# A change to a kernel

A Trainium2 kernel in raw Bass. Each change is traced through the code before it is run; then its result is given, and at the end why.

## The inputs

From the reference program:

~~~python
kernel_name = 'mk_gnn_ffn_d1_gnn_r8_1d9767'
~~~

The reference program's inputs, by name, type and shape:

~~~text
x: float32 [1250, 768]
src: int32 [40000]
dst: int32 [40000]
L0_gnn_W1: float32 [768, 768]
L0_gnn_a_src1: float32 [8, 96]
L0_gnn_a_dst1: float32 [8, 96]
L0_gnn_b1: float32 [768]
L0_gnn_W2: float32 [768, 768]
L0_gnn_a_src2: float32 [1, 768]
L0_gnn_a_dst2: float32 [1, 768]
L0_gnn_b2: float32 [768]
L0_ffn_phi: float32 [64, 16, 768]
L0_ffn_ln_g: float32 [64, 768]
L0_ffn_ln_b: float32 [64, 768]
L0_ffn_w1: float32 [64, 768, 1536]
L0_ffn_b1: float32 [64, 1536]
L0_ffn_w2: float32 [64, 1536, 768]
L0_ffn_b2: float32 [64, 768]
~~~

## The kernel

This version passes the check below. Parts that the changes do not touch are left out, as marked.

~~~python
from contextlib import ExitStack
import concourse.bass as bass
from concourse import mybir
from concourse.alu_op_type import AluOpType as ALU
F32 = mybir.dt.float32
BF16 = mybir.dt.bfloat16
F16 = mybir.dt.float16
U16 = mybir.dt.uint16
I32 = mybir.dt.int32
ACT = mybir.ActivationFunctionType
AX_X = mybir.AxisListType.X
RMAX = bass.bass_isa.ReduceOp.max
NODES = 1250
NP = 125
NT = NODES // NP
D = 768
KD = D // 128
HALF = D // 2
HEADS = 8
HC = D // HEADS
EDGES = 40000
NGROUP = 40
ECH = EDGES // NGROUP // NP
WIN = 50
NWIN = NODES // WIN
SLOPE = 0.2
NO_EDGE = -1e30
MAX_FLOOR = -1e20
EPS_LN = 1e-5
EPS_PHI = 1e-6
EPS_Z = 1e-16
NEXP = 64
PSLOT = 16
SLOTS = NEXP * PSLOT
ST = SLOTS // 128
GE = NEXP // ST
HID = 2 * D
KH = HID // 128
QUAD = 4
SUB = GE // QUAD
RING = 3
RW = QUAD * HID
USES = KD * SUB
PADDED = 3 * PSLOT
NPB = 3
class Chain:
    def __init__(self, eng, sem):
        self.eng, self.sem, self.n, self.base, self.turn = eng, sem, 0, 0, 0
    def step(self, ins):
        ins.then_inc(self.sem, 1)
        self.n += 1
        self.eng.wait_ge(self.sem, self.turn + self.base + self.n)
    def enter(self, i, per):
        self.start, self.per, self.turn = self.n, per, i * per
    def leave(self, count):
        assert self.n - self.start == self.per, (self.n - self.start, self.per)
        self.n, self.turn = self.start, 0
        if isinstance(count, int):
            self.n += count * self.per
        else:
            self.base = count * self.per
def gnn_ffn(nc, x, src, dst, W1, a_src1, a_dst1, b1, W2, a_src2, a_dst2, b2,
            phi, ln_g, ln_b, w1, fb1, w2, fb2, out):
    with ExitStack() as ctx:
        WORDS = 53200
        arena = ctx.enter_context(nc.sbuf_tensor("arena", [128, WORDS], F32))
        ps = ctx.enter_context(nc.psum_tensor("ps", [128, 8, 512], F32))
        def sem(name):
            return ctx.enter_context(nc.semaphore(name))
        def at(off, *shape, parts=128, dtype=F32):
            n = 1
            for s in shape:
                n *= s
            size = 2 if dtype in (BF16, F16, U16) else 4
            words = (n * size + 3) // 4
            assert off + words <= WORDS, (off, words)
            v = arena[0:parts, off:off + words]
            if dtype != F32:
                v = v.bitcast(dtype)
            v = v[:, 0:n]
            if len(shape) == 2:
                v = v.rearrange("p (a b) -> p a b", b=shape[1])
            elif len(shape) == 3:
                v = v.rearrange("p (a b c) -> p a b c", b=shape[1], c=shape[2])
            elif len(shape) == 4:
                v = v.rearrange("p (a b c d) -> p a b c d", b=shape[1], c=shape[2], d=shape[3])
            return v
        H1 = at(0, NT, HEADS, HC + 1, parts=NP)
        CNT_OFF = 7760
        CNT3 = at(CNT_OFF, NT, NODES + WIN, parts=NP, dtype=U16)
        ALS_OFF = CNT_OFF + 6500
        ALS = at(ALS_OFF, HEADS, NODES, parts=NP)
        ALS2 = at(ALS_OFF + 6200, NODES, parts=NP)
        E_OFF = ALS_OFF + 10000
        X = at(E_OFF, NT, D, parts=NP)
        H2 = at(E_OFF, NT, D + 1, parts=NP)
        F_OFF = E_OFF + 7690
        NEGC = at(F_OFF, NODES, parts=NP, dtype=BF16)
        NEGS = at(F_OFF + 625, NT, NODES, parts=NP, dtype=BF16)
        neg_dram = nc.dram_tensor("neg_dram", (NT, NP, NODES), BF16, kind="Internal").ap()
        G_OFF = F_OFF + 6875
        W1A = at(G_OFF, KD, 2, HALF + 8)
        W2A = at(G_OFF, KD, 2, HALF + 1)
        WK = G_OFF + 4704
        TR = [at(WK + 1250 * r, NODES, parts=NP) for r in range(4)]
        TS = [at(F_OFF + 1875 + 1250 * r, NODES, parts=NP) for r in range(2)]
        PR = [at(WK + 5000, NT, NP, parts=NP), at(F_OFF + 4375, NT, NP, parts=NP)]
# ... lines 108 to 110 left out
        SM = WK + 8536
        IDENT = at(SM, 128)
        ALD = at(SM + 128, NT, HEADS, parts=NP)
        ALD2 = at(SM + 208, NT, parts=NP)
        M0 = at(SM + 218, HEADS, parts=NP)
        TN = at(SM + 226, HEADS, parts=NP)
        NM = at(SM + 234, HEADS, parts=NP)
        NL = at(SM + 320, HEADS, parts=NP)
        ALU8 = at(SM + 328, NT, HEADS, parts=NP)
        ALU8B = at(SM + 408, NT, parts=NP)
        RZ = at(SM + 242, HEADS, parts=NP)
        ALSN = [at(SM + 250 + 8 * s, HEADS, parts=NP) for s in range(2)]
        MV = at(SM + 266, NT, 2, parts=NP)
# ... lines 124 to 126 left out
        STD = at(SM + 286, NT, parts=NP)
        RSTD = at(SM + 296, NT, parts=NP)
        XH = [at(WK + 768 * s, D, parts=NP) for s in range(2)]
        XT = [at(WK + 1536 + 750 * s, KD, NP) for s in range(2)]
        AVEC = [at(WK + 3036 + 768 * s, 2, HALF) for s in range(2)]
        BST = at(WK + 4600, NT, 2, 6, parts=NP)
        SRCI = at(F_OFF, NGROUP, ECH, parts=NP, dtype=I32)
        DSTI = at(F_OFF + 320, NGROUP, ECH, parts=NP, dtype=I32)
        SRCF = at(F_OFF + 640, NGROUP * ECH, parts=NP)
        DSTF = at(F_OFF + 960, NGROUP, ECH, parts=NP)
        TA = at(F_OFF + 1280, NGROUP * ECH, parts=NP)
        KEYB = at(F_OFF + 1600, NGROUP * ECH, parts=NP)
        KEYA = at(F_OFF + 1920, NGROUP, ECH, parts=NP)
        KEY = at(F_OFF + 2240, NGROUP, ECH, parts=NP)
        TD = at(F_OFF + 2560, NGROUP, ECH, parts=NP)
        MK = at(F_OFF + 2880, NGROUP, ECH, parts=NP)
        GST = at(F_OFF + 3200, 2, NGROUP, parts=NP)
        GAR = at(F_OFF + 3280, 2, NGROUP, parts=NP)
        SPAN = at(F_OFF + 3360, NGROUP, parts=NP)
        FLG = at(F_OFF + 3400, 2, parts=NP)
        D0 = at(F_OFF + 3404, NGROUP, parts=NP)
        D0I = at(F_OFF + 3444, NGROUP, parts=NP, dtype=I32)
        WPI = at(F_OFF + 3484, 1, parts=NP, dtype=I32)
        IOI = at(F_OFF + 3500, NT * WIN, parts=NP, dtype=I32)
        IOB = at(F_OFF + 4000, 128, parts=NP, dtype=F16)
        IOK = at(F_OFF + 4064, NT * WIN, parts=NP, dtype=F16)
        OHR = ECH
        KEYBH = at(F_OFF + 4320, NGROUP, ECH, parts=NP, dtype=F16)
        OB = [at(WK + 5000 + 512 * s, ECH, 128, parts=NP, dtype=F16) for s in range(2)]
        OK = [at(F_OFF + 4576 + 250 * r, NT * WIN, parts=NP, dtype=F16) for r in range(OHR)]
        CF = [at(WK + 1250 * r, NT, NP, parts=NP) for r in range(2)]
        AW = [at(768 * r, 2, HALF) for r in range(2)]
        AW2 = [at(E_OFF + D * r, 2, HALF) for r in range(4)]
        EL = at(F_OFF + 625, D, parts=NP)
        PHR = at(ALS_OFF, ST, D)
        B2R = at(WK + 7768, D, parts=NP)
        X2 = at(0, NT, D, parts=NP)
        CT_OFF = 7760
        CT = at(CT_OFF, ST, NODES)
        XH2_OFF = CT_OFF + 10000
        XH2 = at(XH2_OFF, NT, D + 1, parts=NP)
        L_OFF = XH2_OFF + 7690
        L = at(L_OFF, NT, SLOTS, parts=NP)
        PHT_OFF = XH2_OFF + RING * RW
        assert PHT_OFF >= L_OFF + NT * SLOTS
        PHT = at(PHT_OFF, KD, SLOTS)
        XGT = at(PHT_OFF, KD, SLOTS)
        CM_OFF = PHT_OFF + 6144
        CMB = at(CM_OFF, SLOTS, parts=NP)
        PRE_OFF = CM_OFF + 1024
        GT = at(PRE_OFF, KD, NEXP)
        BT = at(PRE_OFF + 1152, KD, NEXP)
        FB1T = at(PRE_OFF + 384, KH, NEXP)
        FW = PRE_OFF + 1536
        XC = [at(FW + 768 * s, D, parts=NP) for s in range(2)]
        XCT = [at(FW + 1536 + 750 * s, KD, NP) for s in range(2)]
        XSW = at(FW, D)
        LC = [at(FW + 3040, SLOTS, parts=NP), at(FW + 5988, SLOTS, parts=NP)]
        CC = [at(FW + 4064, SLOTS, parts=NP), at(CM_OFF, SLOTS, parts=NP)]
        DIAG = at(FW + 3040, ST, 128)
        DC = [at(FW + 1536, NT, 128, parts=NP), at(FW + 2816, NT, 128, parts=NP)]
        SM2 = FW + 5088
        assert SM2 + 900 + SLOTS <= SM, (SM2, SM)
        CMX = at(SM2, ST, NT)
        CMN = at(SM2 + 80, ST)
        ONES = at(SM2 + 230, 128)
        NRM = at(SM2 + 360, KD, PSLOT)
        NRR = at(SM2 + 456, KD, PSLOT)
        RM = [at(SM2 + 580 + s, 1, parts=NP) for s in range(2)]
        RS = [at(SM2 + 582 + s, 1, parts=NP) for s in range(2)]
        RI = [at(SM2 + 584 + s, 1, parts=NP) for s in range(2)]
        CSI = at(SM2 + 555, 1)
        SST = at(SM2 + 556, 2, 6)
        SMV = at(SM2 + 568, 2)
        SSD = at(SM2 + 570, 1)
        SRD = at(SM2 + 571, 1)
        SQ = [at(FW, SLOTS), at(FW + 1024, SLOTS)]
        LDP = [at(FW + 2048, D, parts=NEXP), at(FW + 2816, D, parts=NEXP)]
        LDB = at(L_OFF, HID, parts=NEXP)
        RG = [at(XH2_OFF + RW * (RING - 1 - s), QUAD, HID) for s in range(RING)]
        assert XH2_OFF + RW * (RING - 1) >= L_OFF
        CTC = at(CM_OFF, NODES)
        XGS = at(FW - 128, KD, QUAD, PADDED)
        HTS = at(FW + 1024, KH, QUAD, PADDED)
        HS = at(FW + 3328, HID)
        HB = at(FW + 4864, KH, 128)
        YS = at(SM + 128, D)
# ... lines 214 to 216 left out
        def PST(k, n, bank):
            v = ps[:, bank:min(bank + 3, 8), :].rearrange("p a (b n) -> p (a b) n", n=128)
            return v[:, k:k + n, 0:NP]
        def PSW(bank, n, width=128):
            return ps[:, bank:bank + 2, :].rearrange("p a (b n) -> p (a b) n", n=128)[:, 0:n, 0:width]
        def pairs(v, k):
            return v.rearrange("p (c n j) -> p c j n", j=2, n=128)[:, k // 2, k % 2, :]
        def w1_done(g):
            return RING + USES if isinstance(g, int) and g == 0 else g * (2 * USES) + RING
        def w2_done(g):
            return RING + 2 * ST * USES if isinstance(g, int) and g == ST - 1 else g * (2 * USES) + (RING + 3 * USES)
# ... lines 228 to 231 left out
        dve_c = sem("dve_c"); count_c = sem("count_c"); attend_c = sem("attend_c"); act_c = sem("act_c"); pool_c = sem("pool_c")
        span_ready = sem("span_ready"); span_all = sem("span_all"); windows_ready = sem("windows_ready")
        aw_ready = sem("aw_ready"); aw2_ready = sem("aw2_ready"); wa_ready = sem("wa_ready"); h1_ones = sem("h1_ones")
        var_ready = sem("var_ready"); std_ready = sem("std_ready")
        xhat_ready = sem("xhat_ready"); xT_psum = sem("xT_psum"); xT_ready = sem("xT_ready")
        h1_psum = sem("h1_psum"); h1_stored = sem("h1_stored"); als_psum = sem("als_psum"); als_stored = sem("als_stored")
        onehot_ready = sem("onehot_ready"); chunk_counted = sem("chunk_counted"); group_added = sem("group_added"); cnt_done = sem("cnt_done"); keys_known = sem("keys_known"); slot_taken = sem("slot_taken")
        cnt_tile = sem("cnt_tile"); cntT_psum = sem("cntT_psum"); neg_ready = sem("neg_ready")
        neg_in = sem("neg_in"); neg_saved = sem("neg_saved"); upper_ready = sem("upper_ready"); summed = sem("summed"); ald_scaled = sem("ald_scaled"); masked = sem("masked"); shift_ready = sem("shift_ready")
        e_ready = sem("e_ready"); eT_psum = sem("eT_psum"); p_ready = sem("p_ready"); o_psum = sem("o_psum")
        rows_done = sem("rows_done")
        elu_in = sem("elu_in"); elu_exp = sem("elu_exp"); o1_ready = sem("o1_ready")
        o_free = sem("o_free"); o1T_psum = sem("o1T_psum"); o1T_ready = sem("o1T_ready"); h2_psum = sem("h2_psum"); h2_stored = sem("h2_stored")
# ... lines 245 to 267 left out
        def _(sp):
            for v, a in ((SRCI, src), (DSTI, dst)):
                sp.dma_start(v, a.rearrange("(g p j) -> p g j", p=NP, j=ECH)).then_inc(edges_in, 16)
            for v, a in zip(AVEC, (a_src1, a_dst1)):
                sp.dma_start(v.rearrange("p f c -> p (f c)"), a.rearrange("h c -> (h c)")[None, :].to_broadcast([128, D])).then_inc(avec_in, 16)
            for k in range(KD):
                sp.dma_start(W1A[:, k, :, 0:HALF], W1[128 * k:128 * k + 128, :].rearrange("p (f c) -> p f c", f=2)).then_inc(w1_in, 16)
            for i in range(NT):
                sp.dma_start(X[:, i, :], x[NP * i:NP * i + NP, :]).then_inc(x_in, 16)
            sp.dma_start(B1R, b1[None, :].to_broadcast([NP, D])).then_inc(b1row_in, 16)
            sp.wait_ge(h1_psum, NT)
            for k in range(KD):
                sp.dma_start(W2A[:, k, :, 0:HALF], W2[128 * k:128 * k + 128, :].rearrange("p (f c) -> p f c", f=2)).then_inc(w2_in, 16)
            for v, a in zip(AVEC, (a_src2, a_dst2)):
                sp.dma_start(v.rearrange("p f c -> p (f c)"), a[0:1, :].to_broadcast([128, D])).then_inc(avec2_in, 16)
            with sp.Fori(0, NT // 2) as t:
                for s in range(2):
# ... lines 285 to 296 left out
            sp.wait_ge(o1_ready, NT + 1)
            sp.dma_start(B2R, b2[None, :].to_broadcast([NP, D])).then_inc(b2row_in, 16)
            with sp.Fori(1, NT) as i:
                sp.wait_ge(masked2, i)
# ... lines 301 to 319 left out
            def fetch_b2(g):
                sp.wait_ge(ys_ready, g + 1)
                for e in range(GE):
                    sp.dma_start(B2G[PSLOT * e:PSLOT * e + PSLOT, :], fb2[bass.ds(g * GE + e, 1), :].to_broadcast([PSLOT, D])).then_inc(b2g_in, 16)
            fetch(w1, 0, 0)
            with sp.Fori(0, ST - 1) as t:
# ... lines 326 to 336 left out
        def _(pool):
# ... lines 338 to 348 left out
            for k in range(KD):
                for q in range(2):
                    if k:
                        pool.wait_ge(wa_ready, 2 * k + q - 1)
                    g.tensor_tensor(AW[q], W1A[:, k, :, 0:HALF], AVEC[q], ALU.mult).then_inc(aw_ready, 1)
            pool.wait_ge(wa_ready, 2 * KD)
            g.memset(H1[:, :, :, HC:HC + 1], 1.0).then_inc(h1_ones, 1)
# ... lines 356 to 358 left out
            for k in range(KD):
                for q in range(2):
                    n = 2 * k + q
                    if n >= len(AW2):
                        pool.wait_ge(wa2_ready, n - len(AW2) + 1)
                    g.tensor_tensor(AW2[n % len(AW2)], W2A[:, k, :, 0:HALF], AVEC[q], ALU.mult).then_inc(aw2_ready, 1)
            pool.sem_inc(summed, 2)
            with pool.Fori(0, NT) as i:
# ... lines 367 to 372 left out
            def leaky2(i, s):
                pool.wait_ge(upper2_ready, i + 1)
                g.tensor_tensor(TR[s], TR[s], TS[s], ALU.add).then_inc(summed2, 1)
# ... lines 376 to 393 left out
            def keep_x(i, s):
                pool.wait_ge(xc_ready, i + 1)
                g.tensor_copy(XH2[:, bass.ds(i, 1), 0:D].rearrange("p o d -> p (o d)"), XC[s]).then_inc(xh2_stored, 1)
            def keep_l(i, s):
                pool.wait_ge(lc_ready, i + 3)
                g.tensor_copy(L[:, bass.ds(i, 1), :].rearrange("p o d -> p (o d)"), LC[s]).then_inc(l_stored, 1)
# ... lines 400 to 411 left out
            def spaced(i):
                for b in range(SUB):
                    g.tensor_copy(XGS[:, :, :, 2 * PSLOT * b:2 * PSLOT * b + PSLOT],
                                  XGT[:, :, bass.ds(i * 128, 128)].rearrange("p k (q b r) -> p k q b r", b=SUB, r=PSLOT)[:, :, :, b, :]).then_inc(xgs_ready, 1)
            def weights(i):
                g.tensor_copy(CTC, CT[:, bass.ds(i, 1), :].rearrange("p o n -> p (o n)")).then_inc(ctc_ready, 1)
# ... lines 418 to 429 left out
        def _(act):
# ... lines 431 to 447 left out
                    a.copy(ALD[:, bass.ds(t * 2 + s, 1), :].rearrange("p o h -> p (o h)"), ps[0:NP, 5 + 2 * s, HALF:HALF + 8])
                    a.copy(ALSN[s], ps[0:NP, 4 + 2 * s, HALF:HALF + 8]).then_inc(h1_stored, 1)
                for s in range(2):
                    act.wait_ge(als_psum, t * 2 + (s + 1))
                    a.copy(ALS[:, :, bass.ds((t * 2 + s) * NP, NP)],
                           ps[0:NP, 2 * s:2 * s + 2, :].rearrange("p a (b n) -> p (a b) n", n=128)[:, :, 0:NP]).then_inc(als_stored, 1)
            for k in range(KD):
                for q in range(2):
                    n = 2 * k + q
                    act.wait_ge(aw2_ready, n + 1)
                    w = AW2[n % len(AW2)]
                    a.activation(w, w, ACT.Identity, accum_out=W2A[:, k, q, HALF:HALF + 1]).then_inc(wa2_ready, 1)
            act.wait_ge(cnt_done, 1)
            with act.Fori(0, NT // 2) as t:
                for s in range(2):
                    act.wait_ge(cntT_psum, t * 2 + 1)
                    a.copy(CF[s], CNT3[:, :, bass.ds((t * 2 + s) * NP, NP)]).then_inc(cnt_tile, 1)
            act.wait_ge(ald_scaled, 1)
            act.wait_ge(neg_saved, 16 * NT)
            def upper(i, h):
                act.wait_ge(masked, i * HEADS + (h + 1) + 1)
                act.wait_ge(summed, i * HEADS + (h + 1))
                a.activation(TS[h % 2], TR[h % 4], ACT.Relu, scale=(1 - SLOPE) / SLOPE,
                             bias=ALU8[:, bass.ds(i, 1), h:h + 1].rearrange("p a b -> p (a b)")).then_inc(upper_ready, 1)
            def exponential(i, h):
                act.wait_ge(shift_ready, i * HEADS + (h + 1))
                act.wait_ge(summed, i * HEADS + (h + 3))
                a.activation(TR[h % 4], TR[h % 4], ACT.Exp, bias=NL[:, h:h + 1]).then_inc(e_ready, 1)
            def elu_part(i):
                act.wait_ge(elu_in, i + 1)
                a.activation(EL, EL, ACT.Exp).then_inc(elu_exp, 1)
            def by_feature(i):
                act.wait_ge(o1T_psum, i + 1)
                for f in range(2):
                    last = a.copy(O1T[:, 3 * f:3 * f + 3, :], ps[:, f, 0:375].rearrange("p (a b) -> p a b", b=NP))
                last.then_inc(o1T_ready, 1)
            def projected(i):
                act.wait_ge(h2_psum, i + 1)
                for f in range(2):
                    a.copy(H2[:, bass.ds(i, 1), f * HALF:f * HALF + HALF].rearrange("p o d -> p (o d)"), ps[0:NP, 3 + f, 0:HALF])
                a.copy(ALD2[:, bass.ds(i, 1)], ps[0:NP, 4, HALF:HALF + 1])
                a.copy(ALS2N[:, bass.ds(i, 1)], ps[0:NP, 3, HALF:HALF + 1]).then_inc(h2_stored, 1)
            def tile1(i, before, more):
# ... lines 491 to 494 left out
                        by_feature(i - 1)
                    if h + 1 < HEADS:
                        upper(i, h + 1)
                    elif more:
                        upper(i + 1, 0)
                    exponential(i, h)
                if before:
                    projected(i - 1)
            upper(0, 0)
            tile1(0, False, True)
            with act.Fori(1, NT - 1) as i:
                tile1(i, True, True)
            tile1(NT - 1, True, False)
# ... lines 508 to 513 left out
            with act.Fori(0, NT // 2) as t:
                for s in range(2):
                    i = t * 2 + s
                    act.wait_ge(masked2, t * 2 + (s + 1))
                    act.wait_ge(summed2, t * 2 + (s + 1))
                    a.activation(TS[s], TR[s], ACT.Relu, scale=(1 - SLOPE) / SLOPE, bias=ALU8B[:, bass.ds(i, 1)]).then_inc(upper2_ready, 1)
                    act.wait_ge(shift2_ready, t * 2 + (s + 1))
                    act.wait_ge(summed2, t * 2 + (s + 3))
                    a.activation(TR[s], TR[s], ACT.Exp, bias=NL[:, s:s + 1]).then_inc(e2_ready, 1)
            act.wait_ge(var2_ready, 1)
            a.activation(STD, STD, ACT.Sqrt).then_inc(std2_ready, 1)
# ... lines 525 to 543 left out
            def x_by_feature(i, s):
                act.wait_ge(xcT_psum, i + 3)
                for f in range(2):
                    last = a.copy(XCT[s][:, 3 * f:3 * f + 3, :], ps[:, f, 0:375].rearrange("p (a b) -> p a b", b=NP))
                last.then_inc(xcT_ready, 1)
            def logits(i, s):
                act.wait_ge(l_psum, i + 1)
                act.wait_ge(l_stored, i + 1)
                act.wait_ge(lT_psum, i + 1)
                a.copy(LC[s].rearrange("p (a n) -> p a n", n=512), ps[0:NP, 2 + 2 * s:4 + 2 * s, :]).then_inc(lc_ready, 1)
            def combine_exp(i, s):
                act.wait_ge(rm_ready, i + 1)
                act.wait_ge(cT_psum, i + 1)
                a.activation(CC[s], LC[s], ACT.Exp, bias=RM[s], accum_out=RS[s]).then_inc(ce_ready, 1)
            def combine_out(i):
                act.wait_ge(cT_psum, i + 3)
                a.copy(CT[:, :, bass.ds(i * NP, NP)], PSW(6, ST, NP)).then_inc(cT_stored, 1)
# ... lines 561 to 577 left out
            def disp(s, p):
                act.wait_ge(ds_ready, s + 1)
                a.activation(DC[p], DC[p], ACT.Exp).then_inc(dexp_ready, 1)
            def spread(s):
                act.wait_ge(xsv_ready, s + 1)
                a.activation(SSD, SSD, ACT.Sqrt).then_inc(xstd_ready, 1)
            def body(t, more):
                for s in range(2):
                    if more:
                        disp(2 * t + (s + 2), s)
                    spread(2 * t + s)
# ... lines 589 to 596 left out
            def hidden(g):
                act.wait_ge(w_used, w1_done(g))
                act.wait_ge(hT_psum, g + 1)
                a.copy(HS.rearrange("p (j n) -> p j n", n=512), ps[:, 0:3, :]).then_inc(hs_ready, 1)
                act.wait_ge(hb_ready, g + 2)
                if not isinstance(g, int):
                    act.wait_ge(w_used, g * (2 * USES) + (RING + USES))
                for b in range(SUB):
                    last = a.activation(HTS.rearrange("p k q c -> p (k q) c")[:, :, 2 * PSLOT * b:2 * PSLOT * b + PSLOT],
                                        HB.rearrange("p k (q b r) -> p (k q) b r", b=SUB, r=PSLOT)[:, :, b, :], ACT.Gelu)
                last.then_inc(h_ready, 1)
# ... lines 608 to 611 left out
        def _(dve):
# ... lines 613 to 621 left out
            c.step(v.tensor_reduce(GST[:, 0, :], DSTF, AX_X, ALU.min))
            v.tensor_scalar(GST[:, 0, :], GST[:, 0, :], -1.0, None, ALU.mult).then_inc(span_ready, 1)
            def stats(i):
                for f in range(2):
                    c.step(v.bn_stats(BST[:, i, f, :], X[:, i, f * HALF:f * HALF + HALF]))
                c.step(v.bn_aggr(MV[:, i, :], BST[:, i, :, :].rearrange("p f s -> p (f s)")))
            for n in range(2 * KD):
# ... lines 629 to 633 left out
                if n >= KD:
                    for i in range(2 * (n - KD), min(NT, 2 * (n - KD) + 2)):
                        stats(i)
            v.tensor_scalar(STD, MV[:, :, 1], EPS_LN, None, ALU.add).then_inc(var_ready, 1)
            dve.wait_ge(std_ready, 1)
            c.step(v.reciprocal(RSTD, STD))
            with dve.Fori(0, NT // 2) as t:
                for s in range(2):
                    dve.wait_ge(xT_psum, t * 2 + 1)
                    v.tensor_scalar(XH[s], X[:, bass.ds(t * 2 + s, 1), :].rearrange("p o d -> p (o d)"),
                                    MV[:, bass.ds(t * 2 + s, 1), 0:1].rearrange("p a b -> p (a b)"), RSTD[:, bass.ds(t * 2 + s, 1)],
                                    ALU.subtract, ALU.mult).then_inc(xhat_ready, 1)
            c.step(v.tensor_scalar(TA, SRCF, float(NP), None, ALU.is_ge))
            for k in range(2, NT):
                c.step(v.scalar_tensor_tensor(out=TA, in0=SRCF, scalar=float(NP * k), in1=TA, op0=ALU.is_ge, op1=ALU.add))
            c.step(v.scalar_tensor_tensor(out=KEYB, in0=TA, scalar=-float(NP), in1=SRCF, op0=ALU.mult, op1=ALU.add))
            c.step(v.tensor_copy(KEYBH.rearrange("p g j -> p (g j)"), KEYB))
            c.step(v.tensor_scalar(KEYA.rearrange("p g j -> p (g j)"), TA, float(WIN), 1.0, ALU.mult, ALU.add))
            dve.wait_ge(iota_ready, 1)
            c.step(v.tensor_copy(IOK, IOI))
            c.step(v.tensor_scalar(IOB, IOI[:, 0:128], -1.0, None, ALU.add))
            dve.wait_ge(span_all, 1)
            c.step(v.tensor_tensor(SPAN, GAR[:, 0, :], GAR[:, 1, :], ALU.add))
            c.step(v.tensor_reduce(FLG[:, 0:1], SPAN, AX_X, ALU.max))
            c.step(v.tensor_scalar(FLG[:, 1:2], FLG[:, 0:1], WIN - 0.5, None, ALU.is_lt))
            c.step(v.tensor_scalar(WPI, FLG[:, 1:2], 1.0 - NWIN, float(NWIN), ALU.mult, ALU.add))
            v.tensor_scalar(D0, GAR[:, 0, :], -1.0, FLG[:, 1:2], ALU.mult, ALU.mult).then_inc(windows_ready, 1)
            dve.wait_ge(windows_ready, 1)
            nwin = v.value_load(WPI[0:1, 0:1], min_val=1, max_val=NWIN)
            c = Chain(dve, count_c)
            with dve.Fori(0, nwin) as w:
# ... lines 665 to 669 left out
                c.step(v.tensor_tensor(TD, TD, KEYA, ALU.add))
                v.tensor_scalar(D0, D0, float(WIN), None, ALU.add).then_inc(windows_ready, 1)
                dve.wait_ge(windows_ready, w + 2)
                dve.wait_ge(group_added, w * NGROUP + 2)
                dve.wait_ge(cnt_zero, 1)
                c.step(v.tensor_tensor(KEY, TD, MK, ALU.mult))
                dve.sem_inc(keys_known, 1)
                def onehots(g, s):
                    v.tensor_tensor(OB[s][:, :, 0:NP], IOB[:, 0:NP].unsqueeze(1).to_broadcast([NP, ECH, NP]),
                                    KEYBH[:, bass.ds(g, 1), :].rearrange("p o j -> p (o j)").unsqueeze(2).to_broadcast([NP, ECH, NP]), ALU.is_equal)
                    for j in range(ECH):
                        r = j % OHR
                        dve.wait_ge(chunk_counted, (w * NGROUP + g) * ECH + j + 1)
                        v.tensor_scalar(OK[r], IOK, KEY[:, bass.ds(g, 1), j:j + 1].rearrange("p a b -> p (a b)"), None,
                                        ALU.is_equal).then_inc(onehot_ready, 1)
                def window(g):
                    return v.value_load(D0I[0:1, bass.ds(g, 1)], min_val=0, max_val=NODES - 1)
                def added(g, s, d0):
                    dve.wait_ge(chunk_counted, (w * NGROUP + g + 1) * ECH + OHR)
                    dve.wait_ge(group_added, w * NGROUP + g + 2)
                    win = CNT3[:, :, bass.ds(d0, WIN)]
                    v.tensor_tensor(win, ps[0:NP, s, 0:NT * WIN].rearrange("p (a b) -> p a b", b=WIN), win, ALU.add).then_inc(group_added, 1)
                onehots(0, 0)
                with dve.Fori(0, NGROUP // 2 - 1) as t:
# ... lines 694 to 701 left out
                added(NGROUP - 1, 1, second)
            dve.wait_ge(group_added, nwin * NGROUP + 2)
            c = Chain(dve, attend_c)
            v.memset(FLG[:, 0:1], 0.0).then_inc(cnt_done, 1)
            with dve.Fori(0, NT // 2) as t:
                for s in range(2):
                    dve.wait_ge(cntT_psum, t * 2 + s + 1 + 1)
                    v.tensor_scalar(NEGS[:, bass.ds(t * 2 + s, 1), :].rearrange("p o (a n) -> p (o a) n", n=NP), PST(0, NT, 4 * s)[0:NP], 0.5, NO_EDGE, ALU.is_lt, ALU.mult).then_inc(neg_ready, 1)
            dve.wait_ge(b1row_in, 16)
            dve.wait_ge(neg_saved, 16 * NT)
            dve.wait_ge(als_stored, NT + 1)
            dve.wait_ge(h1_stored, NT + 1)
            def shift(al, j, done):
                c.step(v.tensor_scalar(TN[:, j:j + 1], M0[:, j:j + 1], 1 / SLOPE, al, ALU.mult, ALU.add))
                c.step(v.scalar_tensor_tensor(out=NM[:, j:j + 1], in0=TN[:, j:j + 1], scalar=SLOPE, in1=TN[:, j:j + 1],
                                              op0=ALU.mult, op1=ALU.max))
                v.scalar_tensor_tensor(out=NL[:, j:j + 1], in0=al, scalar=SLOPE, in1=NM[:, j:j + 1],
                                       op0=ALU.mult, op1=ALU.subtract).then_inc(done, 1)
            v.tensor_scalar(ALU8, ALD, 1 - SLOPE, None, ALU.mult).then_inc(ald_scaled, 1)
            def mask(i, h):
                if h == 0:
                    dve.wait_ge(neg_in, i * 16 + 16)
                dve.wait_ge(eT_psum, i * HEADS + (h + 1))
                dve.sem_inc(slot_taken, 1)
                v.tensor_tensor_reduce(out=TR[h % 4], in0=NEGC, in1=ALS[:, h, :], scale=SLOPE, scalar=MAX_FLOOR,
                                       op0=ALU.add, op1=ALU.max, accum_out=M0[:, h:h + 1]).then_inc(masked, 1)
                dve.wait_ge(masked, i * HEADS + (h + 1) + 1)
                shift(ALD[:, bass.ds(i, 1), h:h + 1].rearrange("p a b -> p (a b)"), h, shift_ready)
            def weights1(i, h):
                dve.wait_ge(eT_psum, i * HEADS + (h + 5))
                dve.wait_ge(o_psum, i * HEADS + (h + 1))
                v.tensor_tensor(PR[h % 2], PST(0, NT, 3 * (h % 2))[0:NP], CNT3[:, :, bass.ds(i * NP, NP)], ALU.mult).then_inc(p_ready, 1)
            def normalised(i):
                dve.wait_ge(o_psum, i * HEADS + (HEADS + 2))
                q = [ps[0:NP, 6 + f, 0:4 * (HC + 1)].rearrange("p (h c) -> p h c", c=HC + 1) for f in range(2)]
                for f in range(2):
                    c.step(v.tensor_scalar(RZ[:, 4 * f:4 * f + 4], q[f][:, :, HC:HC + 1].rearrange("p h c -> p (h c)"), EPS_Z, None, ALU.add))
                c.step(v.reciprocal(RZ, RZ))
                for f in range(2):
                    last = v.tensor_tensor(O1[:, f * HALF:f * HALF + HALF].rearrange("p (h c) -> p h c", c=HC), q[f][:, :, 0:HC],
                                           RZ[:, 4 * f:4 * f + 4].unsqueeze(2).to_broadcast([NP, 4, HC]), ALU.mult)
                    if f == 0:
                        c.step(last)
                last.then_inc(o_free, 1)
            def below(i):
                dve.wait_ge(o_free, i + 1)
                c.step(v.tensor_tensor(O1, O1, B1R, ALU.add))
                v.tensor_scalar(EL, O1, 0.0, None, ALU.min).then_inc(elu_in, 1)
            def elu(i):
                dve.wait_ge(elu_exp, i + 1)
                c.step(v.tensor_scalar(EL, EL, -1.0, None, ALU.add))
                v.scalar_tensor_tensor(out=O1, in0=O1, scalar=0.0, in1=EL, op0=ALU.max, op1=ALU.add).then_inc(o1_ready, 1)
            def tile1(i, before, more):
                for h in range(HEADS):
                    if h + 3 < HEADS:
                        mask(i, h + 3)
                    weights1(i, h)
                    if before and h < 3:
                        (normalised, below, elu)[h](i - 1)
                    if h + 4 >= HEADS and h + 1 < HEADS and more:
                        mask(i + 1, h + 4 - HEADS)
# ... lines 763 to 774 left out
            dve.wait_ge(h2_stored, NT + 1)
            v.tensor_scalar(ALU8B, ALD2, 1 - SLOPE, None, ALU.mult).then_inc(ald2_scaled, 1)
            def mask2(i, s):
                dve.wait_ge(neg2_in, i * 16 + 16)
                dve.wait_ge(als2_stored, 1)
                dve.sem_inc(slot_taken, 1)
                v.tensor_tensor_reduce(out=TR[s], in0=NEGC, in1=ALS2, scale=SLOPE, scalar=MAX_FLOOR,
                                       op0=ALU.add, op1=ALU.max, accum_out=M0[:, s:s + 1]).then_inc(masked2, 1)
                dve.wait_ge(masked2, i + 1)
                shift(ALD2[:, bass.ds(i, 1)], s, shift2_ready)
            def weights2(i, s):
                dve.wait_ge(eT2_psum, i + 1)
                v.tensor_tensor(PR[s], PST(0, NT, 0)[0:NP], CNT3[:, :, bass.ds(i * NP, NP)], ALU.mult).then_inc(p2_ready, 1)
            def finish2(i, s):
                dve.wait_ge(o2_psum, i + 1)
# ... lines 790 to 838 left out
            def centred(i, s):
                dve.wait_ge(xcT_psum, i + 1)
                dve.wait_ge(xh2_stored, i + 1)
                v.tensor_scalar(XC[s], X2[:, bass.ds(i, 1), :].rearrange("p o d -> p (o d)"),
                                MV[:, bass.ds(i, 1), 0:1].rearrange("p a b -> p (a b)"), RSTD[:, bass.ds(i, 1)],
                                ALU.subtract, ALU.mult).then_inc(xc_ready, 1)
            def slot_softmax(i, s):
                dve.wait_ge(lc_ready, i + 3)
                c.step(v.tensor_reduce(RM[s], LC[s], AX_X, ALU.max))
                v.tensor_scalar(RM[s], RM[s], -1.0, None, ALU.mult).then_inc(rm_ready, 1)
                dve.wait_ge(ce_ready, i + 1)
                c.step(v.reciprocal(RI[s], RS[s]))
                v.tensor_scalar(CC[s], CC[s], RI[s], None, ALU.mult).then_inc(cc_ready, 1)
            def node_max(i):
                dve.wait_ge(lT_psum, i + 3)
                v.tensor_reduce(CMX[:, :, bass.ds(i, 1)].rearrange("p a o -> p (a o)"), PSW(6, ST, NP), AX_X, ALU.max).then_inc(cm_taken, 1)
# ... lines 855 to 858 left out
            AHEAD = 3
# ... lines 860 to 881 left out
            def less(s, p):
                dve.wait_ge(xs_psum, s + 1)
                v.tensor_tensor(DC[p], L[:, :, bass.ds(s * 128, 128)],
                                CMB[:, bass.ds(s * 128, 128)].unsqueeze(1).to_broadcast([NP, NT, 128]), ALU.add).then_inc(ds_ready, 1)
            def inputs(s, p):
# ... lines 887 to 895 left out
                c.step(v.bn_aggr(SMV, SST.rearrange("p f s -> p (f s)")))
                v.tensor_scalar(SSD, SMV[:, 1:2], EPS_LN, None, ALU.add).then_inc(xsv_ready, 1)
                dve.wait_ge(xstd_ready, s + 1)
                c.step(v.reciprocal(SRD, SSD))
                v.tensor_scalar(XSW, XSW, SMV[:, 0:1], SRD, ALU.subtract, ALU.mult).then_inc(xs_ready, 1)
            def gain(s, p):
                dve.wait_ge(xsT_psum, s + 2)
                xg = XGT[:, :, bass.ds(s * 128, 128)].rearrange("p k (n q) -> p k n q", q=PSLOT)
                c.step(v.tensor_tensor(xg, PSW(4 + 2 * p, KD).rearrange("p k (n q) -> p k n q", q=PSLOT),
                                       GT[:, :, bass.ds(s * GE, GE)].unsqueeze(3).to_broadcast([128, KD, GE, PSLOT]), ALU.mult))
                v.tensor_tensor(xg, xg, BT[:, :, bass.ds(s * GE, GE)].unsqueeze(3).to_broadcast([128, KD, GE, PSLOT]),
                                ALU.add).then_inc(xg_ready, 1)
            def body3(t, a, more):
                c.enter(t, 2 * 7)
                for s in range(2):
                    if more:
                        less(a + (s + 2), s)
                    inputs(a + s, s)
                    gain(a + s, s)
# ... lines 915 to 926 left out
            def hidden(g):
                dve.wait_ge(hT_psum, g + 2)
                dve.wait_ge(h_ready, g + 1)
                v.tensor_tensor(HB.rearrange("p k (e r) -> p k e r", r=PSLOT),
                                ps[:, 5:8, :].rearrange("p a (b e r) -> p (a b) e r", e=GE, r=PSLOT),
                                FB1T[:, :, bass.ds(g * GE, GE)].unsqueeze(3).to_broadcast([128, KH, GE, PSLOT]), ALU.add).then_inc(hb_ready, 1)
            def results(g):
                dve.wait_ge(w_used, w2_done(g))
                dve.wait_ge(b2g_in, g * (16 * GE) + 16 * GE)
                dve.wait_ge(part_psum, g * (2 * NT) + 1)
                v.tensor_tensor(YS.rearrange("p (f d) -> p f d", f=2), ps[:, 3:5, 0:HALF], B2G.rearrange("p (f d) -> p f d", f=2),
                                ALU.add).then_inc(ys_ready, 1)
            def onto(g):
                for n in range(2 * NT):
                    dve.wait_ge(part_psum, g * (2 * NT) + (n + 2))
                    xm = X2[:, n // 2, HALF * (n % 2):HALF * (n % 2) + HALF]
                    v.tensor_tensor(xm, ps[0:NP, 5 + n % NPB, 0:HALF], xm, ALU.add).then_inc(part_added, 1)
# ... lines 944 to 953 left out
        def _(pe):
# ... lines 955 to 979 left out
            pe.wait_ge(als_stored, NT + 1)
            pe.wait_ge(windows_ready, 1)
            pe.sem_inc(chunk_counted, OHR)
            nwin = m.value_load(WPI[0:1, 0:1], min_val=1, max_val=NWIN)
            with pe.Fori(0, nwin) as w:
                with pe.Fori(0, NGROUP // 2) as t:
                    for s in range(2):
                        pe.wait_ge(group_added, w * NGROUP + t * 2 + (s + 1))
                        for j in range(ECH):
                            pe.wait_ge(onehot_ready, (w * NGROUP + t * 2 + s) * ECH + j + 1)
                            m.matmul(ps[0:NP, s, 0:NT * WIN], OB[s][:, j, 0:NP], OK[j % OHR], start=(j == 0), stop=(j == ECH - 1)).then_inc(chunk_counted, 1)
            with pe.Fori(0, NT // 2) as t:
                for s in range(2):
                    pe.wait_ge(cnt_tile, t * 2 + s + 1)
                    pe.wait_ge(neg_ready, t * 2 + 1)
                    for k in range(NT):
                        last = m.transpose(PST(k, 1, 4 * s)[0:NP, 0, :], CF[s][:, k, :], IDENT[0:NP, 0:NP])
                    last.then_inc(cntT_psum, 1)
            pe.wait_ge(neg_ready, NT + 1)
            pe.wait_ge(wa2_ready, 2 * KD)
            pe.sem_inc(eT_psum, 4)
            pe.sem_inc(o_psum, 2)
            def turn(i, h):
                pe.wait_ge(e_ready, i * HEADS + (h + 1))
                if h >= 2 or not isinstance(i, int) or i > 0:
                    pe.wait_ge(p_ready, i * HEADS + (h - 1))
                for k in range(NT):
                    last = m.transpose(PST(k, 1, 3 * (h % 2))[0:NP, 0, :], TR[h % 4][:, NP * k:NP * k + NP], IDENT[0:NP, 0:NP])
                last.then_inc(eT_psum, 1)
            def gather(i, h):
                pe.wait_ge(p_ready, i * HEADS + (h + 1))
                for k in range(NT):
                    last = m.matmul(ps[0:NP, 6 + h // 4, (HC + 1) * (h % 4):(HC + 1) * (h % 4) + HC + 1], PR[h % 2][:, k, :], H1[:, k, h, :],
                                    start=(k == 0), stop=(k == NT - 1))
                last.then_inc(o_psum, 1)
            def flip1(i):
                pe.wait_ge(o1_ready, i + 1 + 1)
                for k in range(KD):
                    last = m.transpose(ps[:, k // 3, NP * (k % 3):NP * (k % 3) + NP], O1[:, 128 * k:128 * k + 128], IDENT[0:NP, 0:NP])
                last.then_inc(o1T_psum, 1)
            def project(i):
                pe.wait_ge(o1T_ready, i + 1)
                for f in range(2):
                    for k in range(KD):
                        last = m.matmul(ps[0:NP, 3 + f, 0:HALF + 1], O1T[:, k, :], W2A[:, k, f, :], start=(k == 0), stop=(k == KD - 1))
                last.then_inc(h2_psum, 1)
            def tile1(i, before, more):
                for h in range(HEADS):
                    if before and h == 3:
# ... lines 1029 to 1058 left out
            def turn2(i, s):
                pe.wait_ge(e2_ready, i + 1)
                pe.wait_ge(p2_ready, i + 1)
                for k in range(NT):
                    last = m.transpose(PST(k, 1, 0)[0:NP, 0, :], TR[s][:, NP * k:NP * k + NP], IDENT[0:NP, 0:NP])
                last.then_inc(eT2_psum, 1)
            def gather2(i, s):
                pe.wait_ge(p2_ready, i + 2)
                pe.wait_ge(x2_ready, i + 1)
                for f in range(2):
                    for k in range(NT):
                        last = m.matmul(ps[0:NP, 3 + 2 * s + f, 0:HALF + f], PR[s][:, k, :], H2[:, k, f * HALF:f * HALF + HALF + f],
                                        start=(k == 0), stop=(k == NT - 1))
                last.then_inc(o2_psum, 1)
            def body(i, more):
                turn2(i + 1, 1)
                gather2(i, 0)
                if more:
                    turn2(i + 2, 0)
                gather2(i + 1, 1)
# ... lines 1079 to 1106 left out
            def flip_x(i, s):
                pe.wait_ge(xc_ready, i + 1)
                pe.wait_ge(xcT_ready, i + 1)
                for k in range(KD):
                    last = m.transpose(ps[:, k // 3, NP * (k % 3):NP * (k % 3) + NP], XC[s][:, 128 * k:128 * k + 128], IDENT[0:NP, 0:NP])
                last.then_inc(xcT_psum, 1)
            def product(i, s):
                pe.wait_ge(xcT_ready, i + 2)
                pe.wait_ge(lc_ready, i + 1)
                for f in range(2):
                    for k in range(KD):
                        last = m.matmul(ps[0:NP, 2 + 2 * s + f, :], XCT[s][:, k, :], PHT[:, k, 512 * f:512 * f + 512], start=(k == 0), stop=(k == KD - 1))
                last.then_inc(l_psum, 1)
            def turn_l(i, s):
                pe.wait_ge(lc_ready, i + 3)
                pe.wait_ge(cT_stored, i + 1)
                for k in range(ST):
                    last = m.transpose(PSW(6, ST, NP)[:, k, :], LC[s][:, 128 * k:128 * k + 128], IDENT[0:NP, 0:NP])
                last.then_inc(lT_psum, 1)
            def turn_c(i, s):
                pe.wait_ge(cm_taken, i + 1)
                pe.wait_ge(cc_ready, i + 1)
                for k in range(ST):
                    last = m.transpose(PSW(6, ST, NP)[:, k, :], CC[s][:, 128 * k:128 * k + 128], IDENT[0:NP, 0:NP])
                last.then_inc(cT_psum, 1)
# ... lines 1132 to 1156 left out
            def sums(s, p):
                pe.wait_ge(dexp_ready, s + 1)
                pe.wait_ge(xs_ready, s + 1)
                for f in range(2):
                    for k in range(NT):
                        last = m.matmul(ps[:, 2 * p + f, 0:HALF + f], DC[p][:, k, :], XH2[:, k, f * HALF:f * HALF + HALF + f],
                                        start=(k == 0), stop=(k == NT - 1))
                last.then_inc(xs_psum, 1)
            def flip(s, p):
                pe.wait_ge(xs_ready, s + 3)
                pe.wait_ge(xg_ready, s + 1)
                for k in range(KD):
                    last = m.transpose(PSW(4 + 2 * p, KD)[:, k, :], XSW[:, 128 * k:128 * k + 128], IDENT)
                last.then_inc(xsT_psum, 1)
            def body(s, more):
                sums(s + 1, 1)
                flip(s, 0)
                if more:
                    sums(s + 2, 0)
                flip(s + 1, 1)
# ... lines 1177 to 1187 left out
            def up(g, phase):
                pe.wait_ge(xgs_ready, g * SUB + SUB)
                pe.wait_ge(hs_ready, g + 1)
                for u in range(USES):
                    k, b, slot = u // SUB, u % SUB, u % RING
                    pe.wait_ge(w_in[slot], phase * (32 * USES // RING) + 32 * (u // RING + 1))
                    for j in range(HID // 512):
                        for q in range(QUAD):
                            last = m.matmul(ps[32 * q:32 * q + 32, j, :], XGS[:, k, q, PSLOT * b:PSLOT * b + 32],
                                            RG[slot][:, q, 512 * j:512 * j + 512], start=(u == 0), stop=(u == USES - 1), skip_group_check=True)
                    last.then_inc(w_used, 1)
            def turn_h(g):
                pe.wait_ge(hs_ready, g + 2)
                pe.wait_ge(hb_ready, g + 1)
                for k in range(KH):
                    last = m.transpose(ps[:, 5 + k // 4, 128 * (k % 4):128 * (k % 4) + 128], pairs(HS, k), IDENT)
                last.then_inc(hT_psum, 1)
# ... lines 1205 to 1217 left out
            def combine(g):
                pe.wait_ge(ys_ready, g + 2)
                pe.wait_ge(ctc_ready, g + 1)
                for n in range(2 * NT):
                    i, f = n // 2, n % 2
                    pe.wait_ge(part_added, g * (2 * NT) + (n + 1))
                    m.matmul(ps[0:NP, 5 + n % NPB, 0:HALF], CTC[:, NP * i:NP * i + NP], YS[:, f * HALF:f * HALF + HALF],
                             start=True, stop=True).then_inc(part_psum, 1)
# ... lines 1226 to 1240 left out
_INS = ["x", "src", "dst", "L0_gnn_W1", "L0_gnn_a_src1", "L0_gnn_a_dst1", "L0_gnn_b1", "L0_gnn_W2", "L0_gnn_a_src2",
        "L0_gnn_a_dst2", "L0_gnn_b2", "L0_ffn_phi", "L0_ffn_ln_g", "L0_ffn_ln_b", "L0_ffn_w1", "L0_ffn_b1",
        "L0_ffn_w2", "L0_ffn_b2"]
_OUTS = [((NODES, D), "float32")]
def kernel(**inputs):
# ... lines 1246 to 1251 left out
    for name in _INS:
        a = _np.ascontiguousarray(inputs[name])
        arrays[f"in_{name}_dram"] = a
        args.append(nc.dram_tensor(f"in_{name}_dram", a.shape, _mybir.dt.from_np(a.dtype), kind="ExternalInput").ap())
    for i, (shape, dtype) in enumerate(_OUTS):
        dt = _mybir.dt.from_np(_np.dtype(dtype))
        args.append(nc.dram_tensor(f"out_{i}_dram", shape, dt, kind="ExternalOutput").ap())
# ... lines 1259 to 1262 left out
~~~

## The check

Each version is built for the chip and then run in the instruction-level simulator with its race detector on. The run must end, and the outputs must be finite and agree with the reference within bounds. A version can fail by a data race, a semaphore race, a deadlock, NaN or inf, wrong values, a read of memory that it has not written, or a refusal by the build. The simulator fills memory that was never written with NaN and refuses most reads of bytes that still belong to an earlier tile. The race detector takes semaphore waits and drains, with what follows from them, as order. Queue order serves between TensorE's matmuls and transposes, except in the row-tile case below; on another engine it does not order a compute instruction's write after an earlier compute instruction's read, whatever the distance. It also counts as data races, when nothing orders them, two engines on one PSUM bank and 32-partition quadrant, reads included; two matmuls from different row tiles of one tiling mode into one bank and quadrant; and two Pool instructions in which different Q7 cores both read or both write the same 16 partitions, the cores being counted from each operand's start partition. A wait on an engine's compute instruction covers its earlier compute instructions. Most reads of SBUF or PSUM bytes last written under another tensor's name are refused, padding included.

## Change 1, to the kernel above

~~~diff
--- before.py
+++ after.py
@@ -151,12 +151,12 @@
         IOB = at(F_OFF + 4000, 128, parts=NP, dtype=F16)
         IOK = at(F_OFF + 4064, NT * WIN, parts=NP, dtype=F16)
         OHR = ECH
-        KEYBH = at(F_OFF + 4320, NGROUP, ECH, parts=NP, dtype=F16)
+        OBS = at(WK + 2500, ECH, 128, parts=NP, dtype=F16)
         OB = [at(WK + 5000 + 512 * s, ECH, 128, parts=NP, dtype=F16) for s in range(2)]
         OK = [at(F_OFF + 4576 + 250 * r, NT * WIN, parts=NP, dtype=F16) for r in range(OHR)]
         CF = [at(WK + 1250 * r, NT, NP, parts=NP) for r in range(2)]
         AW = [at(768 * r, 2, HALF) for r in range(2)]
-        AW2 = [at(E_OFF + D * r, 2, HALF) for r in range(4)]
+        AW2 = [at(E_OFF + D * r, 2, HALF) for r in range(10)] + [at(WK + 6250, 2, HALF)]
         EL = at(F_OFF + 625, D, parts=NP)
         PHR = at(ALS_OFF, ST, D)
         B2R = at(WK + 7768, D, parts=NP)
@@ -235,7 +235,7 @@
         var_ready = sem("var_ready"); std_ready = sem("std_ready")
         xhat_ready = sem("xhat_ready"); xT_psum = sem("xT_psum"); xT_ready = sem("xT_ready")
         h1_psum = sem("h1_psum"); h1_stored = sem("h1_stored"); als_psum = sem("als_psum"); als_stored = sem("als_stored")
-        onehot_ready = sem("onehot_ready"); chunk_counted = sem("chunk_counted"); group_added = sem("group_added"); cnt_done = sem("cnt_done"); keys_known = sem("keys_known"); slot_taken = sem("slot_taken")
+        rows_known = sem("rows_known"); squared = sem("squared"); rows_ready = sem("rows_ready"); onehot_ready = sem("onehot_ready"); chunk_counted = sem("chunk_counted"); group_added = sem("group_added"); cnt_done = sem("cnt_done"); keys_known = sem("keys_known"); slot_taken = sem("slot_taken")
         cnt_tile = sem("cnt_tile"); cntT_psum = sem("cntT_psum"); neg_ready = sem("neg_ready")
         neg_in = sem("neg_in"); neg_saved = sem("neg_saved"); upper_ready = sem("upper_ready"); summed = sem("summed"); ald_scaled = sem("ald_scaled"); masked = sem("masked"); shift_ready = sem("shift_ready")
         e_ready = sem("e_ready"); eT_psum = sem("eT_psum"); p_ready = sem("p_ready"); o_psum = sem("o_psum")
@@ -451,12 +451,27 @@
                     act.wait_ge(als_psum, t * 2 + (s + 1))
                     a.copy(ALS[:, :, bass.ds((t * 2 + s) * NP, NP)],
                            ps[0:NP, 2 * s:2 * s + 2, :].rearrange("p a (b n) -> p (a b) n", n=128)[:, :, 0:NP]).then_inc(als_stored, 1)
-            for k in range(KD):
-                for q in range(2):
-                    n = 2 * k + q
+            act.wait_ge(rows_known, 2)
+            act.wait_ge(windows_ready, 1)
+            act.sem_inc(rows_ready, 1)
+            nwin = a.value_load(WPI[0:1, 0:1], min_val=1, max_val=NWIN)
+            with act.Fori(0, nwin) as w:
+                with act.Fori(0, NGROUP // 2) as t:
+                    for s in range(2):
+                        n = w * NGROUP + t * 2 + s
+                        act.wait_ge(rows_ready, n + 1)
+                        for j in range(ECH):
+                            last = a.activation(OBS[:, j, :], IOB, ACT.Square, bias=KEYB[:, bass.ds((t * 2 + s) * ECH + j, 1)])
+                        last.then_inc(squared, 1)
+                        act.wait_ge(squared, n + 1)
+                        act.wait_ge(chunk_counted, n * ECH + 1)
+                        a.activation(OB[s].rearrange("p j n -> p (j n)"), OBS.rearrange("p j n -> p (j n)"), ACT.Relu, scale=-1.0, bias=1.0).then_inc(rows_ready, 1)
+            def second_vectors(first, last):
+                for n in range(first, last):
                     act.wait_ge(aw2_ready, n + 1)
                     w = AW2[n % len(AW2)]
-                    a.activation(w, w, ACT.Identity, accum_out=W2A[:, k, q, HALF:HALF + 1]).then_inc(wa2_ready, 1)
+                    a.activation(w, w, ACT.Identity, accum_out=W2A[:, n // 2, n % 2, HALF:HALF + 1]).then_inc(wa2_ready, 1)
+            second_vectors(0, 2)
             act.wait_ge(cnt_done, 1)
             with act.Fori(0, NT // 2) as t:
                 for s in range(2):
@@ -498,6 +513,8 @@
                     elif more:
                         upper(i + 1, 0)
                     exponential(i, h)
+                    if not before and 2 <= h < HEADS - 1:
+                        second_vectors(2 * h - 2, 2 * h)
                 if before:
                     projected(i - 1)
             upper(0, 0)
@@ -647,11 +664,11 @@
             for k in range(2, NT):
                 c.step(v.scalar_tensor_tensor(out=TA, in0=SRCF, scalar=float(NP * k), in1=TA, op0=ALU.is_ge, op1=ALU.add))
             c.step(v.scalar_tensor_tensor(out=KEYB, in0=TA, scalar=-float(NP), in1=SRCF, op0=ALU.mult, op1=ALU.add))
-            c.step(v.tensor_copy(KEYBH.rearrange("p g j -> p (g j)"), KEYB))
+            v.tensor_scalar(KEYB, KEYB, -1.0, None, ALU.mult).then_inc(rows_known, 1)
             c.step(v.tensor_scalar(KEYA.rearrange("p g j -> p (g j)"), TA, float(WIN), 1.0, ALU.mult, ALU.add))
             dve.wait_ge(iota_ready, 1)
             c.step(v.tensor_copy(IOK, IOI))
-            c.step(v.tensor_scalar(IOB, IOI[:, 0:128], -1.0, None, ALU.add))
+            v.tensor_scalar(IOB, IOI[:, 0:128], -1.0, None, ALU.add).then_inc(rows_known, 1)
             dve.wait_ge(span_all, 1)
             c.step(v.tensor_tensor(SPAN, GAR[:, 0, :], GAR[:, 1, :], ALU.add))
             c.step(v.tensor_reduce(FLG[:, 0:1], SPAN, AX_X, ALU.max))
@@ -675,8 +692,6 @@
                 c.step(v.tensor_tensor(KEY, TD, MK, ALU.mult))
                 dve.sem_inc(keys_known, 1)
                 def onehots(g, s):
-                    v.tensor_tensor(OB[s][:, :, 0:NP], IOB[:, 0:NP].unsqueeze(1).to_broadcast([NP, ECH, NP]),
-                                    KEYBH[:, bass.ds(g, 1), :].rearrange("p o j -> p (o j)").unsqueeze(2).to_broadcast([NP, ECH, NP]), ALU.is_equal)
                     for j in range(ECH):
                         r = j % OHR
                         dve.wait_ge(chunk_counted, (w * NGROUP + g) * ECH + j + 1)
@@ -708,6 +723,7 @@
                     dve.wait_ge(cntT_psum, t * 2 + s + 1 + 1)
                     v.tensor_scalar(NEGS[:, bass.ds(t * 2 + s, 1), :].rearrange("p o (a n) -> p (o a) n", n=NP), PST(0, NT, 4 * s)[0:NP], 0.5, NO_EDGE, ALU.is_lt, ALU.mult).then_inc(neg_ready, 1)
             dve.wait_ge(b1row_in, 16)
+            dve.wait_ge(aw2_ready, 2 * KD)
             dve.wait_ge(neg_saved, 16 * NT)
             dve.wait_ge(als_stored, NT + 1)
             dve.wait_ge(h1_stored, NT + 1)
@@ -985,6 +1001,7 @@
                 with pe.Fori(0, NGROUP // 2) as t:
                     for s in range(2):
                         pe.wait_ge(group_added, w * NGROUP + t * 2 + (s + 1))
+                        pe.wait_ge(rows_ready, w * NGROUP + t * 2 + (s + 2))
                         for j in range(ECH):
                             pe.wait_ge(onehot_ready, (w * NGROUP + t * 2 + s) * ECH + j + 1)
                             m.matmul(ps[0:NP, s, 0:NT * WIN], OB[s][:, j, 0:NP], OK[j % OHR], start=(j == 0), stop=(j == ECH - 1)).then_inc(chunk_counted, 1)
@@ -996,7 +1013,6 @@
                         last = m.transpose(PST(k, 1, 4 * s)[0:NP, 0, :], CF[s][:, k, :], IDENT[0:NP, 0:NP])
                     last.then_inc(cntT_psum, 1)
             pe.wait_ge(neg_ready, NT + 1)
-            pe.wait_ge(wa2_ready, 2 * KD)
             pe.sem_inc(eT_psum, 4)
             pe.sem_inc(o_psum, 2)
             def turn(i, h):
@@ -1018,6 +1034,7 @@
                     last = m.transpose(ps[:, k // 3, NP * (k % 3):NP * (k % 3) + NP], O1[:, 128 * k:128 * k + 128], IDENT[0:NP, 0:NP])
                 last.then_inc(o1T_psum, 1)
             def project(i):
+                pe.wait_ge(wa2_ready, 2 * KD)
                 pe.wait_ge(o1T_ready, i + 1)
                 for f in range(2):
                     for k in range(KD):
~~~

### Trace

1. Hunks in order.
 - `KEYBH` goes; `OBS` comes at `WK+2500`; `AW2` grows from 4 to 11 buffers, ten from `E_OFF` and one at `WK+6250`.
 - New semaphores are `rows_known`, `squared` and `rows_ready`.
 - ACT gets a loop that builds `OB` by Square then Relu, and `second_vectors` is split: 0 to 1 after counting, 2 to 11 inside tile 0.
 - DVE negates `KEYB`, marks `KEYB` and `IOB` with `rows_known`, and drops its `OB` compare.
 - DVE gains `wait_ge(aw2_ready, 2 * KD)`.
 - PE waits on `rows_ready` per group, and its `wa2_ready` wait moves into `project`.

2. Sizes. ECH = 40000/40/125 = 8. `OBS` is 8*128 F16 = 512 words, `WK+2500..3012`. `AVEC` begins at `WK+3036`, `CF` ends at `WK+2500`, and `OB` is `WK+5000..6024`. `XT[1]`, at `WK+2286..3036`, does overlap `OBS`. Does PE still read it? ACT reaches the new loop only after `als_psum` has reached NT. The last h1 matmuls consume `XT`; the lines issuing them are left out, but W2 loads and the ALS stage follow h1, and MATMULs complete in program order according to the Trainium skill's TensorE page. Nothing printed contradicts the order.

3. Values. `IOB` holds iota minus one over 128 columns, and `KEYB` becomes minus the source row within its tile. Square gives (n - row)^2, at most 127^2 = 16129, finite in F16. `scale=-1.0, bias=1.0` with Relu gives 1 at zero, and 0 at any value from 1 up. F16 rounding above 2048 cannot bring a value below 1. The index `(t*2+s)*ECH + j` walks the 320 columns as (g j), last 38*8+8+7 = 319. The result equals the old compare. Columns 125 to 127 of `OB` are now written and are not read by PE.

4. Producers of the operands. `KEYB` is computed under `c.step`, so the in-place negation follows a completed write. It increments `rows_known` to 1, `IOB` increments it to 2, and ACT waits for 2. `IOI` was guarded by `iota_ready`. No printed later line wants positive `KEYB`; `KEYA` comes from `TA`. Dropping two `c.step` calls alters only the builder's own count. `WPI` is under `c.step` before the `D0` instruction raises `windows_ready`, and ACT waits for 1 before `value_load`.

5. ACT against itself. For n = 0, `sem_inc(rows_ready, 1)` meets `rows_ready >= 1`; eight squares run, the last raising `squared` to 1; ACT waits for it; Relu raises `rows_ready` to 2. For n = 1 the wait for 2 means the previous Relu has read `OBS` before the squares overwrite it. For n = 39 the values are 40, `squared` 40, then `rows_ready` 41. A second window starts with n = 40 and waits for 41. The strict FIFO of ScalarE makes the last square stand for the earlier seven.

6. `OB` reuse. `chunk_counted` begins at 8. Group n-2 finishes at 8 + 8(n-1) = 8n. ACT waits for 8n+1: n = 0 needs 1, n = 1 needs 9, n = 2 needs 17, n = 39 needs 313. The last requires the first matmul of group 38, hence all matmuls of group 37, the previous user of `OB[1]`. PE waits `rows_ready >= n+2`, which is exactly Relu n.

7. Could steps 5 and 6 form a cycle? Relu n needs the first matmul of n-1, which needs Relu n-1 and the one-hots in `OK`. DVE writes `OK[j]` for group g after 8g+j+1, matmul (g-1, j). Every dependence points backwards, so no cycle exists. The PE `sem_inc` of 8 precedes any matmul increment, because matmul 0 depends on Relu 0, which waits on that value.

8. The removed DVE compare carried no wait of its own. `OK` keeps its per-chunk waits. `OB` is later covered by `PR[0]`, after `group_added`, `cnt_tile` and further DVE waits, which follow ACT's loop.

9. NEGS. DVE writes `F_OFF+625` onwards, over `KEYB` and `IOB`, once `cntT_psum` is 2 or more. That needs `cnt_tile >= 1`, an ACT copy issued after its last square, so the reads are complete.

10. `AW2` on Pool. Twelve products run, and only n = 11 wraps, onto `AW2[0]`, waiting `wa2_ready >= 1`. ACT supplies it after counting through `second_vectors(0, 2)`. Does counting need Pool work behind that wait? What follows is `sem_inc(summed, 2)` and the attention loop; neither feeds counting. Buffers 0 to 9 span `E_OFF..E_OFF+7680`, all of `X`. Products need `W2A`, whose load SP issues after `h1_psum` reaches NT, so every `X` row has been consumed by then. The Pool lines that wait for the load are left out.

11. `AW2[10]` is `WK+6250..7018`. The definitions there are left out (`O1`, `O1T`, `B1R`). `B2R` at `WK+7768` and 6250+768+750 = 7768 agree with `O1` and `O1T` filling the gap and `B1R` sharing `B2R`; this is an inference. First use of `O1` is `normalised(0)`, after `o_psum >= 10`, the eighth gather. That needs `p_ready` 8, then turn(0,7), then `e_ready >= 8`, an ACT instruction after `second_vectors(10, 12)` at h = 6. The chain closes it, for `O1T` as well.

12. `second_vectors` in tile 0: h = 2 to 6 gives 2-3, 4-5, 6-7, 8-9, 10-11, so `wa2_ready` reaches 12. `project(0)` waits for 12 before reading column HALF of `W2A`. `H2` writes over the `AW2` buffers come in `projected(0)`, after `h2_psum`, which follows that wait. The ones column of `H2` is written in a line not printed.

13. What did the old PE wait protect? It preceded `sem_inc(eT_psum, 4)`, and so DVE's first masks. `TR[2]` and `TR[3]`, `WK+2500..5000`, cover `AVEC`, which Pool reads. The new DVE wait for `aw2_ready` 12 stands before `mask`, and the twelfth product covers the earlier ones. Pool's twelfth product depends only on ACT's vector 0, issued before ACT waits for `cnt_done`, so there is no deadlock. `OBS` under `TR[2]` is covered by the `neg_saved` chain through `cnt_tile`.

14. Legality. Square and Relu on F16 in SBUF with a `[P,1]` fp32 bias are ordinary; the Trainium skill's ScalarE page allows immediate or pointer bias. How the builder turns 1.0 into an operand is not shown.

15. Weighing. No fault is met on the printed lines. The riskiest access is `AW2[10]` beside `O1`, closed by `e_ready` through `o_psum` in `normalised`; next is `AVEC` under `TR[2]`, closed by `dve.wait_ge(aw2_ready, 2 * KD)`. The remaining doubt lies in unprinted writers of the `H2` ones column and in the constant bias. The forecast is a pass.

Verdict before the run: it passes the check (chance of passing: 84 in 100).

### Result

The version passed the check.

## Why change 1 passed

A near version failed with a data race:

~~~text
RaceCondition: Single-core race (core 0)
WRITE(arena) without proper synchronization with prior op READ(arena) which is Pool instruction #36, but this WRITE is only synchronized with Pool instructions through #27.
Prior Instruction I-731 :  PL TensorTensor out=[dt.float32@arena_set+49779:[[53200, 128], [1, 768]]] in=[dt.float32@arena_set+42675:[[53200, 128], [385, 2], [1, 384]], dt.float32@arena_set+46565:[[53200, 128], [1, 768]]] op=AluOpType.mult  update:S[aw2_ready]++1
[cut]
~~~

From that version to this one:

~~~diff
--- before.py
+++ after.py
@@ -724,4 +724,5 @@
                     v.tensor_scalar(NEGS[:, bass.ds(t * 2 + s, 1), :].rearrange("p o (a n) -> p (o a) n", n=NP), PST(0, NT, 4 * s)[0:NP], 0.5, NO_EDGE, ALU.is_lt, ALU.mult).then_inc(neg_ready, 1)
             dve.wait_ge(b1row_in, 16)
+            dve.wait_ge(aw2_ready, 2 * KD)
             dve.wait_ge(neg_saved, 16 * NT)
             dve.wait_ge(als_stored, NT + 1)
~~~

The riskiest place is the first attention masks. `TR[2]` and `TR[3]` fill `WK + 2500` to `WK + 5000`, and `AVEC` lies inside, at `WK + 3036` to `WK + 4572`. The old PE wait `pe.wait_ge(wa2_ready, 2 * KD)` stood before `pe.sem_inc(eT_psum, 4)`, so DVE's `mask` could not start until all twelve Pool products had been summed. The change moves that wait into `project`, which comes too late for the masks. `dve.wait_ge(aw2_ready, 2 * KD)` replaces it: twelve increments mean that every product has read `AVEC`.

The near version lacks only that line. Its message names I-731, a Pool product with output at 49779, which is `WK + 6250` or `AW2[10]`. Its inputs start at 42675, `W2A` for k = 5, q = 0, and at 46565, `AVEC[0]`. That is n = 10. If instruction numbers follow the products, #36 for n = 10 makes #27 n = 1, which is as far as ACT's `second_vectors(0, 2)` had waited, after its one-hot loop and before `act.wait_ge(cnt_done, 1)`.

The writer is cut from the message. It is likely the DVE `mask` into `TR[2]`. The deciding rule comes from the check: a write needs a semaphore path from the earlier read when that read is on another engine. The message shows that this path was missing.

On a chip. No chip run of this version is shown, and a pass in the simulator leaves that open.

The trace in hindsight. The forecast was right. Step 13 decided it, naming the lost PE wait, `TR[2]`/`TR[3]` over `AVEC`, and the new DVE wait.

Step 4 is false in "alters only the builder's own count": each `c.step` also issues a semaphore increment and `self.eng.wait_ge`. ACT's reads are ordered by `rows_known` instead.

Step 13 is false in "depends only on ACT's vector 0": the product also needs `W2A` and `AVEC` loaded, which SP starts after `h1_psum` reaches NT.

Step 15 ranks `AW2[10]` beside `O1` first; the near run broke at the place ranked second.

Steps 2, 10, 11 and 12 rested partly on left-out lines, and step 3 on unseen `IOI` contents. The pass settles, for the simulator, the doubts about the `H2` ones column and the constant bias.

To carry over. When a wait is moved later on one engine, list every buffer that it guarded through semaphores raised after it, including overlapping names in the arena. Check that each new writer there still waits for the last reader.
